# A change to a kernel

A Trainium2 kernel in Tile. Each change is traced through the code before it is run; then its result is given, and at the end why.

## The inputs

From the reference program:

~~~python
kernel_name = 'mk_conv_preact_d4_conv_nhwc256_0eda12'
~~~

The reference program's inputs, by name, type and shape:

~~~text
x: float32 [8, 32, 32, 256]
L0_conv_Wq: float32 [256, 256]
L0_conv_Wk: float32 [256, 256]
L0_conv_Wv: float32 [256, 256]
L0_conv_Wo: float32 [256, 256]
L0_conv_ln_g: float32 [32]
L0_conv_ln_b: float32 [32]
L1_conv_W_up: float32 [1024, 256]
L1_conv_conv_w: float32 [512, 1, 4]
L1_conv_conv_b: float32 [512]
L1_conv_Wq: float32 [128, 4, 4]
L1_conv_Wk: float32 [128, 4, 4]
L1_conv_Wv: float32 [128, 4, 4]
L1_conv_W_i: float32 [8, 1536]
L1_conv_b_i: float32 [8]
L1_conv_W_f: float32 [8, 1536]
L1_conv_b_f: float32 [8]
L1_conv_norm_w: float32 [512]
L1_conv_skip: float32 [512]
L1_conv_W_down: float32 [256, 512]
L2_conv_qkv_w: float32 [768, 256]
L2_conv_qkv_b: float32 [768]
L2_conv_proj_w: float32 [256, 256]
L2_conv_proj_b: float32 [256]
L2_conv_rpb: float32 [8, 13, 13]
L3_conv_w_qkv: float32 [768, 256]
L3_conv_w_qn: float32 [32]
L3_conv_w_kn: float32 [32]
L3_conv_w_wp: float32 [16, 256]
L3_conv_b_wp: float32 [16]
L3_conv_w_on: float32 [256]
L3_conv_w_out: float32 [256, 256]
~~~

## The kernel

This version passes the check below. Parts that the changes do not touch are left out, as marked.

~~~python
import math
import numpy as np
import concourse.bacc as bacc
import concourse.bass as bass
import concourse.tile as tile
from concourse import mybir
from concourse.bass_utils import run_bass_kernel_spmd
F32 = mybir.dt.float32
AF = mybir.ActivationFunctionType
ALU = mybir.AluOpType
AX = mybir.AxisListType
PSUM = bass.MemoryType.PSUM
P = 128
SIDE = 32
L = SIDE * SIDE
# ... lines 16 to 19 left out
def halves():
    return [(h, slice(h * HALF, (h + 1) * HALF)) for h in range(2)]
def shape_constants():
# ... lines 23 to 27 left out
    ).astype(f)
    same = (p[:, None] // 32 == p[None] // 32).astype(np.float64)
    k["k_hd"] = np.stack([np.eye(P) - same / 32, same / 32], 1).astype(f)
    half = (1.0 / (f(10000.0) ** np.linspace(0.0, 1.0, 16, dtype=f))).astype(f)
    angle = np.repeat(half, 2)[p % 32]
    ang = (np.arange(63, dtype=f)[None] * angle[:, None]).astype(f).astype(np.float64)
# ... lines 34 to 38 left out
    n = (s * 32.0 ** -0.5)[np.arange(8).reshape(2, 4)[:, p // 32]]
    k["k_rot"] = np.concatenate(
        [np.cos(ang), np.sin(ang) * sign, n.transpose(1, 0, 2).reshape(P, 64)], 1
    ).astype(f)
# ... lines 43 to 47 left out
    k["k_ret"] = m.reshape(HEADS, P, 60 * 32).transpose(1, 0, 2).astype(f)
    head = (p[:, None] // 64 == p[None] // 64).astype(np.float64)
# ... lines 50 to 56 left out
    ).astype(f)
    two = (p[:, None] // 64 == np.arange(2)[None]).astype(f)
    k["k_l1_sel"] = np.concatenate([two / 64, np.zeros((P, 30))], 1).astype(f)
    q, kn = np.arange(64), np.arange(NWIN)
# ... lines 61 to 63 left out
    r = np.sqrt(dr.astype(f) ** 2 + dc.astype(f) ** 2)
    win = np.stack([np.where(ok, r, 0.0), np.where(ok, 0.0, -MASK_OUT)], 1)
    k["k_win3"] = np.tile(win, (2, 1, 1)).astype(f)
    one = np.zeros((P, 32), f)
    one[:, 8] = 1.0
    k["k_sel3"] = np.concatenate(
# ... lines 70 to 75 stand in the diff
    return t.reshape(t.shape[0] // P, P, t.shape[1]).transpose(1, 0, 2)
def _cols(v):
    return np.asarray(v).reshape(-1, P).T
def layouts(inputs):
    i = {n: np.asarray(v) for n, v in inputs.items()}
    x = i["x"]
    a = {}
    a["x"] = x.reshape(-1, C).T.reshape(2, P, -1).transpose(1, 0, 2)
# ... lines 84 to 88 left out
    a["l1_par"] = np.concatenate(
        [i["L1_conv_conv_w"].reshape(4, P, 4).transpose(1, 0, 2)]
        + [_cols(i["L1_conv_" + n])[:, :, None] for n in ("conv_b", "skip")],
        2,
    )
    a["l1_blk"] = np.stack(
        [i["L1_conv_W" + n].reshape(4, P, 4).transpose(1, 0, 2) for n in "qkv"], 1
# ... lines 96 to 99 left out
    for q in range(2):
        nw[:, q, q] = i["L1_conv_norm_w"].reshape(4, 2, 64)[:, q]
    a["l1_nw"] = nw.reshape(P, P)
# ... lines 103 to 105 left out
    a["l2_par"] = np.concatenate([_cols(qkv_b), _cols(i["L2_conv_proj_b"])], 1)
    idx = near_index()
    rpb = i["L2_conv_rpb"].reshape(HEADS, -1)
    a["l2_rpb"] = np.where(idx[:, None] >= 0, rpb[:, idx].transpose(1, 0, 2), MASK_OUT).astype(
        rpb.dtype
    )
    a["l3_qkv"] = _wt(i["L3_conv_w_qkv"])
    a["l3_out"] = _wt(i["L3_conv_w_out"])
    a["l3_wp"] = _wt(i["L3_conv_w_wp"])
    a["l3_bwp"] = i["L3_conv_b_wp"]
# ... lines 116 to 122 stand in the diff
    def __init__(self, nc, pool, images, a):
        self.nc, self.pool, self.images = nc, pool, images
        idg = pool.tile([P, 2, P], F32, name="idg")
        nc.sync.dma_start(idg, a["k_id"])
        self.ident = idg[:, 0, :]
        self.g8 = idg[:, 1, :]
        self.mhalf = pool.tile([P, 2], F32, name="mhalf")
        nc.vector.memset(self.mhalf, -0.5)
        self.ring = None
# ... lines 132 to 135 left out
class GroupNorm:
    def __init__(self, K, n_img, by=1.0):
        self.K, self.pool, self.by = K, K.pool, by
        self.gn = K.pool.tile([P, n_img, 2, 2], F32, name="gn", bufs=4)
# ... lines 140 to 150 left out
    def mean(self, b, later=None):
        nc, mv, gm = self.K.nc, self.t[b], self.gn[:, b, 1]
        q = self.pool.tile([P, 2], F32, name="gn_q", bufs=2)
        ps = self.K.ring("gn_ps")
        nc.tensor.matmul(ps[:, 0:2], self.K.g8, mv[:, :, 0], start=True, stop=True)
        self.t[b] = q
        def rest():
            nc.vector.tensor_copy(gm, ps[:, 0:2])
            nc.vector.tensor_sub(q, mv[:, :, 0], ps[:, 0:2])
            for c in range(2):
                qc = q[:, c : c + 1]
                nc.vector.tensor_scalar(qc, qc, qc, mv[:, c, 1:2], ALU.mult, ALU.add)
# ... lines 163 to 166 left out
    def root(self, b, later=None):
        nc, rs = self.K.nc, self.gn[:, b, 0]
        ps = self.K.ring("gn_ps")
        nc.tensor.matmul(ps[:, 0:2], self.K.g8, self.t.pop(b), start=True, stop=True)
        def rest():
            nc.vector.tensor_scalar(rs, ps[:, 0:2], 1e-5, self.by, ALU.add, ALU.mult)
            nc.gpsimd.tensor_tensor(rs, rs, self.K.mhalf[:, 0:2], ALU.pow)
        rest() if later is None else later.append(rest)
    def shift(self, b):
        for c in range(2):
            gm = self.gn[:, b, 1, c : c + 1]
            self.K.nc.vector.tensor_scalar(
                gm, gm, self.gn[:, b, 0, c : c + 1], -1.0, ALU.mult, ALU.mult
            )
    def apply(self, eng, b, c, out, x):
        rs, gm = self.gn[:, b, 0, c : c + 1], self.gn[:, b, 1, c : c + 1]
        eng.tensor_scalar(out, x, rs, gm, ALU.mult, ALU.add)
class First:
    def __init__(self, K, src, n_img, a, by=1.0):
        self.K, self.src, self.a = K, src, a
        self.gn = GroupNorm(K, n_img, by)
# ... lines 188 to 215 left out
class First1(First):
# ... lines 217 to 219 left out
    def early(self):
# ... lines 221 to 224 left out
        full, ps = {}, {}
# ... lines 226 to 237 left out
        def spread(c):
            bm3 = self.k4[:, 1].rearrange("p (n o) -> p n o", o=4)
            for s in range(3):
                nc.gpsimd.tensor_mul(
                    full[c % 2][:, s].rearrange("p (n o) -> p n o", o=4),
                    self.blk[:, s, c, :].unsqueeze(1).to_broadcast([P, 32, 4]), bm3,
                )
        def products(c):
            f, p = full[c % 2], K.ring("prep_ps")
# ... lines 247 to 255 left out
        def take(c):
            p = ps.pop(c)
            nc.vector.tensor_scalar(self.bdg[:, c], p[:, 0:P], 0.125, None, ALU.mult)
# ... lines 259 to 264 left out
        for c in range(4):
            units += [lambda c=c, f=f: f(c) for f in (spread, products, take)]
# ... lines 267 to 271 left out
class First3(First):
# ... lines 273 to 278 left out
    def early(self):
        nc, a, pool = self.K.nc, self.a, self.K.late
        def loads():
            self.bwp = pool.tile([P, 16], F32, name="bwp")
            nc.sync.dma_start(self.bwp, a["l3_bwp"].partition_broadcast(P))
            self.sel = pool.tile([P, 64], F32, name="sel3")
            nc.sync.dma_start(self.sel, a["k_sel3"])
            self.spread = pool.tile([P, 2, P], F32, name="spread")
            nc.sync.dma_start(self.spread[:, 0], a["k_spread"])
            nc.sync.dma_start(self.spread[:, 1], a["k_spread"])
            self.won = pool.tile([P, 2, P], F32, name="won")
            nc.sync.dma_start(
                self.won.rearrange("p a b -> p (a b)"), a["l3_qkn"].partition_broadcast(P)
# ... lines 292 to 294 left out
            self.win = pool.tile([P, 2, NWIN], F32, name="win3")
# ... lines 296 to 298 left out
        def factors():
            won, spread = self.won, self.spread
            nc.vector.tensor_scalar(self.bwp, self.bwp, 0.5, None, ALU.mult)
            nc.gpsimd.tensor_scalar(self.wo, self.wo, 0.5, None, ALU.mult)
            nc.vector.tensor_mul(won[:, 0], won[:, 0], won[:, 1])
            nc.vector.scalar_tensor_tensor(
# ... lines 305 to 316 stand in the diff
            self.gn.shift(0)
            self.xq = self.K.big("xq")
        by_blocks(self.K.nc, self.gn, 0, c, self.xq, self.x)
def blocks(t):
    return t.rearrange("p (i c j) -> p c i j", c=4, j=8)
# ... lines 322 to 326 left out
def image_parts(x):
    return [[x[:, c, hs] for _, hs in halves()] for c in range(2)]
# ... lines 329 to 332 left out
    def add(self, at, unit):
        self.units.append((at, self.last, unit))
        self.last += 1
# ... lines 336 to 344 left out
def layer0(tc, K, src, dst, n_img, a, first):
    nc = tc.nc
    with tc.tile_pool(name="l0c", bufs=1) as cp, tc.tile_pool(
        name="l0w", bufs=1
    ) as wk, tc.tile_pool(name="l0p", bufs=1, space=PSUM) as pp:
# ... lines 350 to 354 left out
        ones = cp.tile([P, 32], F32, name="ones32")
# ... lines 356 to 370 left out
        nc.vector.memset(ones, 1.0)
# ... lines 372 to 374 left out
        nc.vector.tensor_scalar(wm, wm, 1.0 / 32, None, ALU.mult)
        for k in range(2):
            nc.vector.tensor_sub(
                wv[:, k].rearrange("p (h d) -> p h d", h=HEADS), w2[:, k],
                wm[:, k].unsqueeze(2).to_broadcast([P, HEADS, 32]),
# ... lines 380 to 389 left out
        xn, v, qk, hT, nm, dn, turned = ({} for _ in range(7))
        fill = Fillers()
        K.ring = lambda name: pair(name)[:, 0, :]
        gn = GroupNorm(K, n_img)
        def normed(b):
            gn.shift(b)
            xn[b] = wk.tile([P, 2, L], F32, name="xn")
            for c in range(2):
                gn.apply(nc.gpsimd, b, c, xn[b][:, c, :], x[b][:, c, :])
        def values(b, u):
# ... lines 400 to 402 left out
            for t in range(2):
                tok = slice((2 * u + t) * P, (2 * u + t + 1) * P)
# ... lines 405 to 409 left out
            nc.scalar.copy(
                v[b][:, 2 * u : 2 * u + 2, :].rearrange("p t c -> p (t c)"), ps
            )
        def project(b, s, c, h):
            if h == 0:
                turned[0] = wk.tile([P, L], F32, name="sh")
                turned[1] = wk.tile([P, L], F32, name="xc")
            sh, xc = turned[0], turned[1]
            ps = pair("qk_ps")[:, 0]
            hs = slice(h * HALF, (h + 1) * HALF)
            for kc in range(2):
                nc.tensor.matmul(
                    ps, w[:, s, kc, c * P : (c + 1) * P], xn[b][:, kc, hs],
                    start=kc == 0, stop=kc == 1,
                )
            nc.vector.stream_shuffle(sh[:, hs], ps, [i ^ 1 for i in range(32)])
            nc.scalar.copy(xc[:, hs], ps)
            if h == 0:
                return
            d = wk.tile([P, L], F32, name=f"qk{s}{c}")
            qk[b, s, c] = d
            nc.gpsimd.tensor_mul(v3(sh), v3(sh), hankel(63))
            nc.gpsimd.tensor_mul(v3(xc), v3(xc), hankel(0))
            if s == 1:
                nc.gpsimd.tensor_add(d, xc, sh)
            else:
                nc.gpsimd.tensor_add(xc, xc, sh)
                o = 126 + 32 * c
                nc.gpsimd.tensor_mul(
                    v3(d), v3(xc), rot[:, o : o + 32].unsqueeze(2).to_broadcast([P, 32, 32])
                )
        def tail(b, c):
            m, d = nm.pop((b, c)), dn.pop((b, c))
# ... lines 443 to 448 left out
            def var():
                ps = pair("var_ps")
                for h, hs in halves():
                    nc.tensor.matmul(ps[:, h], hd[:, 1, :], sq[:, hs], start=True, stop=True)
# ... lines 453 to 455 left out
            def norm(h):
                hs = slice(h * HALF, (h + 1) * HALF)
                nc.vector.tensor_mul(sq[:, hs], m[:, h], sq[:, hs])
# ... lines 459 to 463 left out
        def output(b, m, h):
            ps = pair("o_ps")[:, 0]
            hs = slice(h * HALF, (h + 1) * HALF)
            for kc in range(2):
                nc.tensor.matmul(
                    ps, w[:, 2, kc, m * P : (m + 1) * P], hT[b][:, kc, hs],
                    start=kc == 0, stop=kc == 1,
                )
            d = x[b][:, m, hs]
# ... lines 473 to 477 left out
        def prepare(b):
            n = 32 * b
            for i in range(4):
                fill.add(
                    n + (0, 1, 3, 4)[i],
                    lambda s=1 - i // 2, h=i % 2: project(b, s, 1, h),
                )
            if b == 0 and n_img > 1:
                x[1] = load(1)
                measure(1, 6)
            if b + 2 < n_img:
# ... lines 489 to 492 left out
            if b + 1 < n_img:
                fill.add(n + 15, lambda: normed(b + 1))
                for i in range(4):
                    fill.add(
                        n + (17, 18, 20, 21)[i],
                        lambda s=1 - i // 2, h=i % 2: project(b + 1, s, 0, h),
# ... lines 499 to 505 left out
        def follow(nx):
            n = 32 * n_img
# ... lines 508 to 517 left out
        quads = [
            (b, c, h, kb)
            for b in range(n_img)
# ... lines 521 to 525 left out
        def scores(n):
            b, c, h, kb = quads[n]
            o = (28 - 4 * kb) * 32 + HALF * h
            for i in range(2):
                s = pair("s")
                for j in (2 * i, 2 * i + 1):
                    g = slice(32 * j, 32 * j + 32)
# ... lines 533 to 542 left out
        def sums(n):
# ... lines 544 to 546 left out
            for j in range(4):
                g = slice(32 * j, 32 * j + 32)
                nc.tensor.matmul(
                    acc["sm"][g, :], ones, ea[n, j // 2][:, j % 2, :],
# ... lines 551 to 567 left out
        def nums(n):
# ... lines 569 to 571 left out
            for j in range(4):
                g = slice(32 * j, 32 * j + 32)
                vc = slice(c * P + 32 * j, c * P + 32 * j + 32)
# ... lines 575 to 579 left out
            if kb == 7:
                if h == 0:
                    nm[b, c] = wk.tile([P, 2, HALF], F32, name="nm", bufs=2)
                nc.scalar.copy(nm[b, c][:, h], acc["num"])
        engines = {mybir.EngineType.PE, mybir.EngineType.DVE, mybir.EngineType.Activation}
        with tc.manual_schedule(engines=engines):
# ... lines 586 to 588 left out
            normed(0)
            for s in (1, 0):
                for h in range(2):
                    project(0, s, 0, h)
            for u in range(4):
                values(0, u)
            N = len(quads)
            if K.next:
                follow(K.next)
            for n in range(N + 2):
                if n % 32 == 0 and n < N:
                    prepare(n // 32)
                if n < N:
# ... lines 602 to 605 left out
                if 1 <= n <= N:
                    nums(n - 1)
                if n < N:
# ... lines 609 to 611 left out
NCH = 4
DH = 64
def layer1(tc, K, src, dst, n_img, a, first):
    nc = tc.nc
    NS = 2 * n_img
    GRP = min(4, n_img)
# ... lines 618 to 620 left out
    ) as cp:
        banks = {}
        def ring(name):
            pool, n = banks["m"]
            return pool.tile([P, HALF], F32, tag="m", name=name, bufs=n)
        K.ring = ring
        x, xm, xa, sz, conv = ({} for _ in range(5))
# ... lines 628 to 637 left out
        x[0], wup, bdg, bdv, gw = first.x, first.wup, first.bdg, first.bdv, first.gw
        par = const("par", "l1_par")
        gbias = const("gbias", "l1_gb")
        sel = const("sel", "k_l1_sel")
# ... lines 642 to 651 left out
        gn = first.gn
        def normed(s):
            if s % 2 == 0:
                gn.shift(s // 2)
            for c in range(2):
                gn.apply(nc.gpsimd, s // 2, c, seg(s)[:, c], seg(s)[:, c])
# ... lines 658 to 660 left out
        NG = n_img // GRP
# ... lines 662 to 666 left out
        def up(s, m):
            ps = ring("up_ps")
# ... lines 669 to 674 left out
        def project(s, c):
            if c == 0:
                new = wk.tile([P, 4, 3 + HALF], F32, name="xm", bufs=2)
                if s % 2 == 0:
                    nc.gpsimd.memset(new[:, :, 0:3], 0.0)
                else:
                    nc.gpsimd.tensor_copy(new[:, :, 0:3], xm[s - 1][:, :, HALF:])
                xm[s] = new
                xa[s] = wk.tile([P, 4, HALF], F32, name="xa", bufs=3)
            nc.scalar.copy(xm[s][:, c, 3:], up(s, c))
            if c == 3:
                nc.sync.dma_start(xmd[s], xm[s][:, :, 3:])
        def convolve(s, c):
# ... lines 688 to 693 left out
            for k in range(1, 4):
                nc.vector.scalar_tensor_tensor(
                    ps, xm[s][:, c, k : k + HALF], par[:, c, k : k + 1], ps,
                    ALU.mult, ALU.add,
                )
        def silu_a(s, c):
            nc.scalar.activation(xa[s][:, c], conv.pop((s, c)), AF.Silu)
            if c == 3:
                nc.sync.dma_start(xad[s], xa[s])
        def silu_z(s, c):
# ... lines 704 to 706 left out
            if c == 3:
                nc.sync.dma_start(szd[s], sz.pop(s))
        def gates(s):
            ps = ring("gate_ps")[:, 0:P]
# ... lines 711 to 734 left out
        def rows(i, temp, table):
# ... lines 736 to 779 left out
            def exps():
                table()
                for k in ("sp", "f", "lc"):
                    nc.scalar.activation(q[k], q[k], AF.Exp)
                nc.sync.dma_start(rowd[i][1], q["sp"])
                nc.sync.dma_start(rowd[i][2], q["lc"])
# ... lines 786 to 807 left out
        N = NCH * NS
# ... lines 809 to 900 left out
        ) as pp, tc.tile_pool(
            name="l1g", bufs=1, space=PSUM, reuse_waits="tile"
        ) as gp, tc.manual_schedule(engines={E.PE, E.Activation, E.DVE, E.Pool}):
# ... lines 904 to 909 left out
            for b in range(1, n_img):
# ... lines 911 to 918 left out
                at(u + 1, normed, 2 * b + 1)
# ... lines 920 to 930 left out
            for u in range(4 * NS + 3):
                s, c = divmod(u, 4)
                if s < NS:
                    project(s, c)
# ... lines 935 to 945 left out
        ) as sp_, tc.manual_schedule(engines={E.PE, E.Activation, E.DVE, E.Pool}):
# ... lines 947 to 962 left out
            def scores(n):
                s = n // NCH
                sc = [ring(f"sc{p}").rearrange("p (c n) -> p c n", c=4) for p in range(2)]
                for c in range(4):
                    for p in range(2):
                        hp = slice(64 * p, 64 * p + 64)
# ... lines 969 to 975 left out
            def within(n):
                s, t = n // NCH, n % NCH
                first = n % (2 * NCH) == 0
                nb = sums[:, t // 2, (t % 2) * P : (t % 2) * P + P]
                pn = ring("num_ps").rearrange("p (c n) -> p c n", c=4)
                num[n] = pn
                d, vt = dt.pop(n), values[n % 2]
                for p in range(2):
                    one = hot[:, 32 - p : 64 - p]
                    for c in range(4):
                        nc.tensor.matmul(
                            nb[32 * c : 32 * c + 32], one, d[:, c, p],
                            start=p == 0, stop=first and p == 1, skip_group_check=True,
                        )
                for c in range(4):
                    for p in range(2):
                        nc.tensor.matmul(
                            pn[64 * p : 64 * p + 64, c], vt[:, c, p, 0:DH], d[:, c, p],
                            start=c == 0, stop=first and c == 3, skip_group_check=True,
                        )
            def across(n):
                s, t = n // NCH, n % NCH
                first = n % (2 * NCH) == 0
                pn = num.pop(n)
                if not first:
                    old, q = states[n % 2], gr.pop(n)
# ... lines 1002 to 1017 left out
                nc.scalar.copy(num[s, "s"][:, :, tok(n)], pn)
                nc.scalar.activation(sq[s][:, :, tok(n)], pn, AF.Square)
                if t % 2:
                    h = slice((t // 2) * 2 * P, (t // 2) * 2 * P + 2 * P)
                    m, ps = nrow[s][:, h], sums[:, t // 2]
                    nc.vector.tensor_max(m, lows[s % 2][:, h], ps)
                    nc.vector.scalar_tensor_tensor(m, ps, -1.0, m, ALU.mult, ALU.max)
            def decay(n):
                if 0 < n % (2 * NCH) < 2 * NCH - 1:
                    s, t = n // NCH, n % NCH
                    decayed[n] = wk.tile([P, 4, 130], F32, name="decayed")
                    e = rb[s][:, :, t * P + P - 1 : t * P + P].to_broadcast([P, 4, 130])
                    nc.gpsimd.tensor_mul(decayed[n], states[n % 2], e)
            def update(n):
# ... lines 1032 to 1034 left out
                first = n % (2 * NCH) == 0
                w, vt, new = xaw.pop(n), values[n % 2], states[(n + 1) % 2]
                ps = ring("kv_ps").rearrange("p (c d) -> p c d", c=4)
# ... lines 1038 to 1044 left out
                if first:
                    for p in range(2):
                        hp = slice(64 * p, 64 * p + 64)
# ... lines 1048 to 1052 left out
                dc = decayed.pop(n)
                for p in range(2):
                    hp = slice(64 * p, 64 * p + 64)
                    o = slice(66 * p, 66 * p + DH)
                    nc.vector.tensor_add(new[hp, :, o], dc[hp, :, o], ps[hp, :, 0:DH])
                o = slice(DH, DH + 2)
# ... lines 1059 to 1064 left out
            def spread_rows(s, w):
                m = nrow[s][:, w]
                ps = ring("var_ps")[:, 0 : w.stop - w.start]
                for c in range(4):
                    nc.tensor.matmul(
                        ps[32 * c : 32 * c + 32], sel, sq[s][:, c, w], start=True, stop=True
# ... lines 1071 to 1074 left out
            def finish(s, i, w):
                ps = [ring("bc_ps")[:, 0 : w.stop - w.start] for _ in range(2)]
                for j in range(2):
                    r = slice(64 * i + 32 * j, 64 * i + 32 * j + 32)
                    nc.tensor.matmul(ps[j], bcw[r], nrow[s][r, w], start=True, stop=True)
                for j in range(2):
# ... lines 1081 to 1083 left out
                    nc.vector.scalar_tensor_tensor(
                        h, xa[s][:, c, w], par[:, c, 5:6], ps[j], ALU.mult, ALU.add
                    )
                    nc.gpsimd.tensor_mul(h, h, sz[s][:, c, w])
            def down(s, m, w):
                ps = ring("dn_ps")[:, 0 : w.stop - w.start]
# ... lines 1090 to 1103 left out
            for s in range(NS - 1):
                n, w = NCH * (s + 1), slice(0, HALF)
# ... lines 1106 to 1111 left out
            s, w = NS - 1, [slice(0, 2 * P), slice(2 * P, HALF)]
            at(N - 2, 1, squared, s, w[0])
            at(N - 2, 2, spread_rows, s, w[0])
            at(N - 1, 2, finish, s, 0, w[0])
# ... lines 1116 to 1119 left out
            ):
                at(N, 0, f, s, *args)
            def units(n, k):
                for f in todo.pop((n, k), []):
# ... lines 1124 to 1148 left out
            for n in range(N):
                if n + 4 < N:
# ... lines 1151 to 1153 left out
                if n + 1 < N:
                    queries(n + 1)
                units(n, 0)
                if n + 1 < N:
# ... lines 1158 to 1164 left out
                if n + 1 < N:
# ... lines 1166 to 1170 left out
                if n + 2 < N:
                    masked(n + 2)
                if K.next:
                    follow(N - n)
            units(N, 0)
NWIN = 14 * 14
# ... lines 1177 to 1185 left out
        self.np = self.parts[0][1] * nc
# ... lines 1187 to 1229 left out
class Stream:
    def __init__(self, K, wk, pp, pairs, n_img, ebufs):
        self.nc, self.K, self.wk, self.pp = K.nc, K, wk, pp
        self.pairs = pairs
        self.groups = [(b, c, t) for b in range(n_img) for c in range(2) for t in pairs]
# ... lines 1235 to 1241 left out
        self.slots = at
    def ring(self, name):
        return self.pp.tile([P, HALF], F32, tag="m", name=name, bufs=8)
    def prob(self, n):
        if n not in self.e:
            self.e[n] = self.wk.tile([P, 4, NWIN], F32, name="e", bufs=self.ebufs)
        return self.e[n]
    def scores(self, n, bias, scale):
        nc = self.nc
        b, c, t = self.groups[n]
        s = [self.ring(f"s{j}") for j in range(4)]
        q, k = self.q[b, c], self.k[b, c]
        for g in range(2):
            for j in range(4):
                ch = slice(32 * j, 32 * j + 32)
# ... lines 1257 to 1262 left out
        e = self.prob(n)
        self.mx[n] = self.wk.tile([P, 4], F32, name="mx", bufs=self.ebufs)
        for j in range(4):
            nc.vector.tensor_tensor_reduce(
                e[:, j, self.lead : self.lead + t.nk], in0=s[j][:, : t.nk], in1=bias(n, j), scale=scale,
                scalar=3.0e38, op0=ALU.add, op1=ALU.min,
                accum_out=self.mx[n][:, j : j + 1],
            )
    def probs(self, n):
        t = self.groups[n][2]
        mx = self.mx.pop(n)
        su = self.wk.tile([P, 4], F32, name="su", bufs=4)
        p = self.e[n][:, :, self.lead : self.lead + t.nk]
        for j in range(4):
            self.nc.scalar.activation(
                p[:, j], p[:, j], AF.Exp, scale=-1.0, bias=mx[:, j : j + 1],
                accum_out=su[:, j : j + 1],
            )
        self.nc.vector.reciprocal(su, su)
        self.nc.gpsimd.tensor_mul(p, p, su.unsqueeze(2).to_broadcast([P, 4, t.nk]))
    def turn(self, n, copies):
# ... lines 1284 to 1286 left out
        e = self.e.pop(n)
        pts = self.wk.tile([P, 2, HALF], F32, name="pts", bufs=3)
        self.pts[n] = pts
        for i in range(2):
            ps = self.ring("pt")
# ... lines 1292 to 1299 left out
    def values(self, n):
# ... lines 1301 to 1304 left out
        pts = self.pts.pop(n)
        v, at = self.v[b, c], self.slot[t]
        o = self.ring("o")
# ... lines 1308 to 1327 left out
    def value_unit(self, strip, dst, pairs, copy):
        ps = self.ring("vt")
        n, w = 0, pairs[0].np
        for t in pairs:
            src = strip(t.col)
            for g in range(2):
                for r0, nr, used in t.parts:
                    r = t.krs[g] + r0
                    self.nc.tensor.transpose(
                        ps[:w, n * P : n * P + P],
                        src[:, r * t.nc : (r + nr) * t.nc], self.K.ident,
                    )
                    n += 1
        at = self.slot[pairs[0]]
        copy(
            dst[:w, at : at + n, :], ps[:w, : n * P].rearrange("p (s c) -> p s c", c=P)
        )
class DiscStream(Stream):
    ROW = 14
# ... lines 1347 to 1353 stand in the diff
        self.nc.gpsimd.memset(self.tiles[i], 0.0)
    def tile(self, n):
        return self.tiles[n % self.ebufs]
    def prob(self, n):
        return self.tile(n)[:, :, self.ROW : self.ROW + NWIN]
    def scores(self, n):
        b, c, t = self.groups[n]
        s = [self.ring(f"s{j}") for j in range(4)]
        q, k = self.q[b, c], self.k[b, c]
        for g in range(2):
            for j in range(4):
                ch = slice(32 * j, 32 * j + 32)
                self.nc.tensor.matmul(
                    grid(s[j][64 * g : 64 * g + 64, :NWIN], self.ROW),
# ... lines 1368 to 1372 left out
    def logits(self, n):
        s, e = self.s.pop(n), self.prob(n)
        self.mx[n] = self.wk.tile([P, 4], F32, name="mx", bufs=self.ebufs)
        for j in range(4):
            self.nc.vector.tensor_tensor_reduce(
                e[:, j], in0=s[j][:, :NWIN], in1=e[:, j], scale=MASK_SCALE,
                scalar=3.0e38, op0=ALU.add, op1=ALU.min,
                accum_out=self.mx[n][:, j : j + 1],
# ... lines 1381 to 1396 stand in the diff
        ps = self.ring("pt")
        for j in range(2):
            for k in range(2):
                at = (2 * j + k) * P
                self.nc.tensor.transpose(
# ... lines 1402 to 1406 left out
    def values(self, n):
        b, c, t = self.groups[n]
        pts = self.pts.pop(n)
        v, at = self.v[b, c], 5 * t.col + t.rows[0]
        o = self.ring("o")
# ... lines 1412 to 1426 left out
    def value_unit(self, strips, dst, u):
        ps = self.ring("vt")
        for i in range(4):
            col, r = divmod(4 * u + i, 5)
            self.nc.tensor.transpose(
                ps[: self.PART, i * P : i * P + P],
# ... lines 1433 to 1439 stand in the diff
def layer2(tc, K, src, dst, n_img, a, first):
    nc = tc.nc
    sc = 32.0**-0.5
    pairs, nbias = near_pairs()
    with tc.tile_pool(name="l2c", bufs=1, reuse_waits="tile") as cp, tc.tile_pool(
        name="l2w", bufs=1, reuse_waits="tile"
    ) as wk, tc.tile_pool(name="l2p", bufs=1, space=PSUM, reuse_waits="tile") as pp:
        st = Stream(K, wk, pp, pairs, n_img, 4)
        K.ring = st.ring
        x, xr, vT = {}, {}, {}
# ... lines 1450 to 1452 left out
        x[0], w = first.x, first.w
# ... lines 1454 to 1460 left out
        nc.vector.tensor_scalar(par[:, 0:2], par[:, 0:2], -sc, None, ALU.mult)
        gn = first.gn
        def normed(b, c):
            if c == 0:
                gn.shift(b)
            gn.apply(nc.gpsimd, b, c, x[b][:, c], x[b][:, c])
        def project(b, s, c, h):
            if h == 0:
                d = wk.tile([P, L], F32, name="qkv"[s] + "T", bufs=3 if s < 2 else 2)
                cur[s] = d
                if s == 0:
                    st.q[b, c] = d
                elif s == 1:
                    st.k[b, c] = grid(d, SIDE)
                else:
                    vT[b, c] = d
            d = cur[s]
            ps = st.ring("qkv_ps")
            for kc in range(2):
                o = s * C + c * P
                nc.tensor.matmul(
                    ps, w[:, kc, o : o + P], x[b][:, kc, h * HALF : (h + 1) * HALF],
                    start=kc == 0, stop=kc == 1,
                )
            bs = par[:, 2 * s + c : 2 * s + c + 1]
            if s == 0:
                nc.scalar.activation(
                    d.rearrange("p (c i j) -> p i c j", c=4, j=8)[:, 16 * h : 16 * h + 16],
                    ps.rearrange("p (i c j) -> p i c j", c=4, j=8),
                    AF.Identity, bias=bs, scale=-sc,
                )
                return
            d = d[:, h * HALF : (h + 1) * HALF]
            if s == 1:
                nc.scalar.activation(d, ps, AF.Identity, bias=bs)
                return
            nc.vector.tensor_scalar(d, ps, bs, None, ALU.add)
            if h == 1:
                t = wk.tile([P, 1600], F32, name="strips")
                strips[b, c] = t
                v = vT.pop((b, c))
                def cols(off, step, n):
                    x = v[:, off : off + 1]
                    return bass.AP(x.tensor, x.offset, [x.ap[0], [step, 2], [SIDE, SIDE], [1, n]])
                nc.gpsimd.tensor_copy(
                    t[:, 0:704].rearrange("p (s i j) -> p s i j", s=2, j=11), cols(0, 21, 11)
                )
                nc.gpsimd.tensor_copy(
                    t[:, 704:].rearrange("p (s i j) -> p s i j", s=2, j=14), cols(5, 8, 14)
                )
        def negated(h):
            if h < 2:
                nc.scalar.activation(bias[:, h], bias[:, h], AF.Copy, scale=-1.0)
            else:
                nc.gpsimd.tensor_scalar(bias[:, h], bias[:, h], -1.0, None, ALU.mult)
        cur, strips = {}, {}
# ... lines 1517 to 1519 left out
        def vturn(b, c, u):
            if u == 0:
                st.v[b, c] = wk.tile([P, st.slots, P], F32, name="v", bufs=2)
            def strip(col):
                o, n = soff[col]
                return strips[b, c][:, o : o + n]
            st.value_unit(strip, st.v[b, c], vunits[u], nc.scalar.copy)
        def output(b, m, h):
            if m == 0 and h == 0:
                xr[b] = load(wk.tile([P, 2, L], F32, name="xr", bufs=2), b)
            hs = slice(h * HALF, (h + 1) * HALF)
            ps = st.ring("pr_ps")
            for kc in range(2):
                nc.tensor.matmul(
                    ps, wp[:, kc, m * P : (m + 1) * P], st.o[b, kc][:, hs],
                    start=kc == 0, stop=kc == 1,
                )
            nc.vector.scalar_tensor_tensor(
                xr[b][:, m, hs], ps, par[:, 6 + m : 7 + m], xr[b][:, m, hs],
                ALU.add, ALU.add,
            )
            if m == 1 and h == 1:
                nc.sync.dma_start(dst[:, :, b * L : (b + 1) * L], xr.pop(b))
        fill = Fillers()
        def prepare(b):
            if b:
# ... lines 1546 to 1549 left out
                for c in range(2):
                    fill.add(16 * b - 9.5 + c / 2, lambda c=c: normed(b, c))
            units = []
            for c in range(2):
                for s in (2, 0, 1):
                    for h in range(2):
                        units.append(lambda s=s, c=c, h=h: project(b, s, c, h))
# ... lines 1557 to 1562 left out
        N = len(st.groups)
        E = mybir.EngineType
        with tc.manual_schedule(engines={E.PE, E.Activation, E.DVE, E.Pool}):
            for b in range(n_img):
# ... lines 1567 to 1570 left out
            if K.next:
                nx, n = K.next, 16 * n_img
# ... lines 1573 to 1593 left out
            for n in range(N + 2):
                if n + 1 < N:
                    front(n + 1)
                if n < N:
                    st.probs(n)
                fill.emit(n)
                if 1 <= n <= N:
                    st.turn(n - 1, [nc.scalar.copy, nc.vector.tensor_copy])
# ... lines 1602 to 1604 left out
PADW = SIDE + 6
MASK_SCALE = 5000.0
def layer3(tc, K, src, dst, n_img, a, first):
    nc = tc.nc
    pairs = disc_pairs()
    with tc.tile_pool(name="l3c", bufs=1, reuse_waits="tile") as cp, tc.tile_pool(
        name="l3w", bufs=1, reuse_waits="tile"
    ) as wk, tc.tile_pool(name="l3p", bufs=1, space=PSUM, reuse_waits="tile") as pp:
        x, xq, vT, disc, xr, fac, sqs = {}, {}, {}, {}, {}, {}, {}
# ... lines 1614 to 1616 left out
        xq[0], w = first.xq, first.w
        kpad = [cp.tile([P, PADW, PADW], F32, name=f"kp{i}") for i in range(3)]
        strips = cp.tile([P, 4, PADW + 2, 14], F32, name="strips")
        for t in (kpad[0], strips):
            nc.gpsimd.memset(t, 0.0)
        st = DiscStream(K, wk, cp, pp, pairs, n_img, 9)
# ... lines 1623 to 1629 stand in the diff
            if c == 0:
                gn.shift(b)
                xq[b] = K.big("xq")
            by_blocks(nc, gn, b, c, xq[b], x[b])
        def part(t):
            return t.rearrange("p (c i j) -> p c i j", c=2, j=8)
        def dest(J, s, h):
            b, c = divmod(J, 2)
            if s == 0:
                return part(st.q[b, c][:, h * HALF : (h + 1) * HALF])
            if s == 1:
                o = 3 + 16 * h
                return st.k[b, c][:, 3 : 3 + SIDE, o : o + 16].rearrange(
                    "p i (c j) -> p c i j", j=8
                )
            return blocks(vT[b, c])[:, 2 * h : 2 * h + 2]
# ... lines 1646 to 1649 left out
        def project(J, s, h):
            b, c = divmod(J, 2)
            if h == 0:
                if s == 0:
                    st.q[b, c] = wk.tile([P, L], F32, name="qT", bufs=3)
                elif s == 1:
                    st.k[b, c] = kpad[J % 3]
                else:
                    vT[b, c] = wk.tile([P, L], F32, name="vT", bufs=5)
            ps = st.ring("qkv_ps")
            for kc in range(2):
                o = s * C + c * P
                nc.tensor.matmul(
                    ps, w[:, kc, o : o + P], xq[b][:, kc, h * HALF : (h + 1) * HALF],
                    start=kc == 0, stop=kc == 1,
                )
            th = half_silu(ps)
            def rest():
                d = dest(J, s, h)
                if s == 0:
                    q = st.q[b, c][:, h * HALF : (h + 1) * HALF]
                    nc.vector.scalar_tensor_tensor(q, th, 1.0, ps, ALU.add, ALU.mult)
                for k in range(2 if s else 0):
                    nc.vector.scalar_tensor_tensor(
                        d[:, k], part(th)[:, k], 1.0, part(ps)[:, k], ALU.add, ALU.mult
                    )
                if s == 2:
                    return
                if h == 0:
                    sqs[s] = wk.tile([P, L], F32, name="sq", bufs=4)
                sq = sqs[s][:, h * HALF : (h + 1) * HALF]
                nc.gpsimd.tensor_mul(part(sq), d, d)
            return rest
        def discs(b, u):
            if u == 0:
                disc[b] = wk.tile([P, 8, 16], F32, name="disc", bufs=2)
            ps = st.ring("wp_ps")
            for i in range(4):
                tok = slice((4 * u + i) * P, (4 * u + i + 1) * P)
# ... lines 1689 to 1693 left out
            def rest():
                d = disc[b][:, 4 * u : 4 * u + 4, :]
                nc.vector.tensor_add(
                    d, ps.rearrange("p (t g) -> p t g", g=P)[:, :, 0:16],
                    bwp.unsqueeze(1).to_broadcast([P, 4, 16]),
# ... lines 1699 to 1701 left out
                nc.vector.scalar_tensor_tensor(d, th, 1.0, d, ALU.add, ALU.mult)
# ... lines 1703 to 1705 left out
                nc.vector.tensor_scalar(wd, wd, md / 2, md / 2 + 0.5, ALU.mult, ALU.add)
                nc.vector.tensor_scalar(sp, sp, 9.5 / 4, 10.5 / 4, ALU.mult, ALU.add)
                nc.vector.scalar_tensor_tensor(wd, wd, -1.0, sp, ALU.mult, ALU.mult)
            return rest
        def soft(n):
            b, c, t = st.groups[n]
            i, e = pairs.index(t), st.prob(n)
# ... lines 1713 to 1718 left out
        def masked(n):
            e = st.prob(n)
            nc.gpsimd.tensor_add(e, e, win[:, 1].unsqueeze(1).to_broadcast([P, 4, NWIN]))
        def roots(J, b):
            ps = st.ring("ms_ps")
            heads = J < 2 * n_img
            for s in (0, 1):
                for h in range(2):
                    if heads:
                        i = 32 * (2 * s + h)
                        nc.tensor.matmul(
                            ps[i : i + 32], sel[:, 0:32], sqs[s][:, h * HALF : (h + 1) * HALF],
                            start=True, stop=b is None or s == 1, skip_group_check=True,
                        )
            for c in range(2):
                for h in range(2):
                    if b is not None:
                        nc.tensor.matmul(
                            ps[32 * h : 32 * h + 32], sel[:, 32:64],
                            sqs["o", c][:, h * HALF : (h + 1) * HALF],
                            start=c == 0 and not heads, stop=c == 1, skip_group_check=True,
                        )
            n = P if heads else 64
            r = wk.tile([P, HALF], F32, name="fac", bufs=2)
            nc.scalar.preload_act_table_set("natural_log_exp_and_others")
# ... lines 1744 to 1756 stand in the diff
            v = grid(vT[b, c], SIDE)
            for out, first, step, n in ((3, 0, 21, 11), (560, 5, 8, 14)):
                i, o = v[:, 0:1, first : first + 1], strips[:, 0:1, 4:5, 0:1]
                ostep = 3 * 560 - 3 if n == 11 else 560
                nc.gpsimd.tensor_copy(
                    bass.AP(o.tensor, o.offset + out, [o.ap[0], [ostep, 2], [14, SIDE], [1, n]]),
                    bass.AP(i.tensor, i.offset, [i.ap[0], [step, 2], [SIDE, SIDE], [1, n]]),
                )
        def vturn(J, u):
# ... lines 1766 to 1783 stand in the diff
            ps = st.ring("out_ps")
            for kc in range(2):
                nc.tensor.matmul(
                    ps, wo[:, kc, m * P : (m + 1) * P], st.o[b, kc][:, hs],
                    start=kc == 0, stop=kc == 1,
                )
            y = half_silu(ps)
            def rest():
                nc.vector.scalar_tensor_tensor(y, y, 1.0, ps, ALU.add, ALU.mult)
                r = xr.pop((b, m, h))
# ... lines 1794 to 1801 left out
        fill = Fillers()
        def plan_chunk(J):
            n, (b, c) = 8 * J, divmod(J, 2)
            if J == 0:
                return
# ... lines 1807 to 1815 stand in the diff
            if b:
                fill.add(n - 27.5, lambda: load(b))
                for i in range(4):
                    fill.add(
                        max(n - 23.5, -3) + i / 2,
                        lambda i=i: gn.stats(b, image_parts(x[b]), i),
                    )
# ... lines 1823 to 1838 stand in the diff
                fill.add(at, lambda i=i: output(b, i // 2, i % 2))
# ... lines 1840 to 1849 stand in the diff
            for u in range(5):
                at = 8 * J + (-2, -1.5, -1, -0.5, 1.5)[u]
                fill.add(at, lambda J=J, u=u: vturn(J, u))
        N = len(st.groups)
        later = []
# ... lines 1855 to 1858 left out
        def finish():
            while later:
                later.pop(0)()
        def start():
            units(-11)
            rest = [discs(0, 0), discs(0, 1), project(0, 1, 0)]
            rest[0]()
            rest[2]()
            r = project(0, 1, 1)
# ... lines 1868 to 1870 left out
            for h in range(2):
                project(0, 0, h)()
            soft(1)
            rest = [project(0, 2, h) for h in range(2)]
            for f in rest:
                f()
# ... lines 1877 to 1884 stand in the diff
            for t in kpad[1:]:
                nc.gpsimd.memset(t, 0.0)
        E = mybir.EngineType
        with tc.manual_schedule(engines={E.PE, E.Activation, E.DVE, E.Pool}):
            start()
            for n in range(-4, N + 3):
                if 0 <= n + 3 < N:
                    b, c, t = st.groups[n + 3]
# ... lines 1893 to 1900 stand in the diff
                if 0 <= n - 2 < N:
                    st.turn(n - 2, 0)
                finish()
                if 1 < n + 5 < N:
                    soft(n + 5)
                if 0 <= n < N:
                    st.divide(n)
                units(n + 0.5)
                if 0 <= n - 2 < N:
                    st.turn(n - 2, 1)
                finish()
                if 0 <= n - 3 < N:
                    st.values(n - 3)
                if 1 < n + 5 < N:
                    masked(n + 5)
            for n in range(N + 3, N + 32):
# ... lines 1917 to 1920 left out
def body(tc, a, out, layers=LAYERS):
    nc = tc.nc
    n_img = a["x"].shape[2] // L
# ... lines 1924 to 1927 left out
    with tc.tile_pool(name="base", bufs=1) as bp, tc.tile_pool(name="images", bufs=1) as ip:
        K = Base(nc, bp, ip, a)
        first = {}
        for i, layer in enumerate(layers):
            if layer in kinds:
                kind, by = kinds[layer]
                first[i] = kind(K, x[i], n_img, a, by)
        if 0 in first:
            with tc.tile_pool(name="firstp", bufs=1, space=PSUM) as pp:
                K.ring = lambda name: pp.tile([P, HALF], F32, tag="m", name=name, bufs=2)
                first[0].alone()
        def run(i):
            K.next = first.get(i + 1)
            layers[i](tc, K, x[i], x[i + 1], n_img, a, first.get(i))
# ... lines 1942 to 1946 left out
def kernel(**inputs):
# ... lines 1948 to 1959 left out
    y = y.transpose(1, 0, 2).reshape(C, -1).T.reshape(-1, SIDE, SIDE, C)
    return np.ascontiguousarray(y)
~~~

## The check

Each version is built for the chip and then run in the instruction-level simulator with its race detector on. The run must end, and the outputs must be finite and agree with the reference within bounds. A version can fail by a data race, a semaphore race, a deadlock, NaN or inf, wrong values, a read of memory that it has not written, or a refusal by the build. The simulator fills memory that was never written with NaN and refuses most reads of bytes that still belong to an earlier tile. Tile gives a tile its slot at its first write; tiles of one tag take their slots in the order in which the code first writes them, while other ready work may be reordered; a deadlock over slots is found when the kernel is built.

## Change 1, to the kernel above

~~~diff
--- before.py
+++ after.py
@@ -70,6 +70,7 @@
         [(p[:, None] // 32 == np.arange(32)[None]) / 32.0, one / 256.0], 1
     ).astype(f)
     k["k_spread"] = (p[:, None] % 32 == p[None] // 32).astype(f)
+    k["k_one8"] = np.tile(p[:, None] % 32 == 8, (1, P)).astype(f)
     return {n: np.ascontiguousarray(v) for n, v in k.items()}
 def _wt(w):
     t = np.asarray(w).T
@@ -116,7 +117,7 @@
     a["l3_qkn"] = np.concatenate(
         [np.tile(i["L3_conv_w_" + n], 4) for n in ("qn", "kn")]
     )
-    a["l3_on"] = i["L3_conv_w_on"].reshape(2, P)
+    a["l3_on"] = _cols(i["L3_conv_w_on"])
     a.update(shape_constants())
     return {n: np.ascontiguousarray(v) for n, v in a.items()}
 class Base:
@@ -305,12 +306,9 @@
                 spread[:, 0], won[:, 0], -(32.0**-0.5) / MASK_SCALE, spread[:, 0],
                 ALU.mult, ALU.mult,
             )
-            nc.vector.memset(won, 0.0)
         def weight():
-            for h in range(2):
-                nc.sync.dma_start(
-                    self.won[32 * h + 8 : 32 * h + 9], a["l3_on"].unsqueeze(0)
-                )
+            nc.sync.dma_start(self.won[:, 0], a["k_one8"])
+            nc.sync.dma_start(self.won[:, 1, 0:2], a["l3_on"])
         return [loads, factors, weight]
     def norm(self, c):
         if c == 0:
@@ -1347,7 +1345,7 @@
     PART = 8 * ROW
     def __init__(self, K, wk, cp, pp, pairs, n_img, ebufs):
         super().__init__(K, wk, pp, pairs, n_img, ebufs)
-        self.slots, self.s = 20, {}
+        self.slots, self.s, self.su = 20, {}, {}
         shape = [P, 4, 2 * self.PART]
         self.tiles = [cp.tile(shape, F32, name=f"e{i}") for i in range(ebufs)]
     def clear(self, i):
@@ -1381,16 +1379,16 @@
             )
     def exps(self, n):
         mx, e = self.mx.pop(n), self.prob(n)
-        self.su = self.wk.tile([P, 4], F32, name="su", bufs=4)
+        su = self.su[n] = self.wk.tile([P, 4], F32, name="su", bufs=4)
         for j in range(4):
             self.nc.scalar.activation(
                 e[:, j], e[:, j], AF.Exp, scale=-1.0, bias=mx[:, j : j + 1],
-                accum_out=self.su[:, j : j + 1],
+                accum_out=su[:, j : j + 1],
             )
     def divide(self, n):
-        e = self.prob(n)
-        self.nc.vector.reciprocal(self.su, self.su)
-        self.nc.gpsimd.tensor_mul(e, e, self.su.unsqueeze(2).to_broadcast([P, 4, NWIN]))
+        e, su = self.prob(n), self.su.pop(n)
+        self.nc.vector.reciprocal(su, su)
+        self.nc.gpsimd.tensor_mul(e, e, su.unsqueeze(2).to_broadcast([P, 4, NWIN]))
     def turn(self, n, i):
         if i == 0:
             self.pts[n] = self.wk.tile([P, 2, HALF], F32, name="pts", bufs=2)
@@ -1433,7 +1431,7 @@
                 strips[:, col, 8 * r : 8 * r + 8].rearrange("p i j -> p (i j)"),
                 self.K.ident,
             )
-        self.nc.scalar.copy(
+        return lambda: self.nc.vector.tensor_copy(
             dst[: self.PART, 4 * u : 4 * u + 4, :],
             ps[: self.PART, :].rearrange("p (s c) -> p s c", c=P),
         )
@@ -1623,7 +1621,8 @@
         for i in range(3):
             st.clear(i)
         K.ring = st.ring
-        bwp, sel, spread, won = first.bwp, first.sel, first.spread, first.won
+        bwp, sel, spread = first.bwp, first.sel, first.spread
+        ones, on = first.won[:, 0], first.won[:, 1, 0:2]
         wo, win, eps = first.wo, first.win, first.eps
         gn = first.gn
         def normed(b, c):
@@ -1744,13 +1743,15 @@
             nc.scalar.activation(r[:n], ps[:n], AF.Ln, bias=eps[:n])
             nc.scalar.activation(r[:n], r[:n], AF.Exp, scale=-0.5)
             fac[J] = r
-        def head_scale(J, s, h):
-            g = slice(32 * (2 * s + h), 32 * (2 * s + h) + 32)
-            ps = st.ring("fac_ps")
-            nc.tensor.matmul(ps, spread[g, s], fac[J][g], start=True, stop=True)
+        def head_scale(J, s):
+            ps = [st.ring("fac_ps") for _ in range(2)]
+            for h in range(2):
+                g = slice(32 * (2 * s + h), 32 * (2 * s + h) + 32)
+                nc.tensor.matmul(ps[h], spread[g, s], fac[J][g], start=True, stop=True)
             def rest():
-                d = dest(J, s, h)
-                nc.vector.tensor_mul(d, d, part(ps))
+                for h in range(2):
+                    d = dest(J, s, h)
+                    nc.vector.tensor_mul(d, d, part(ps[h]))
             return rest
         def in_strips(J):
             b, c = divmod(J, 2)
@@ -1766,18 +1767,21 @@
             b, c = divmod(J, 2)
             if u == 0:
                 st.v[b, c] = wk.tile([P, st.slots, P], F32, name="v", bufs=2)
-            st.value_unit(strips, st.v[b, c], u)
+            return st.value_unit(strips, st.v[b, c], u)
         def tail_sq(b, c):
             sqs["o", c] = wk.tile([P, L], F32, name="sq", bufs=4)
             nc.gpsimd.tensor_mul(sqs["o", c], st.o[b, c], st.o[b, c])
-        def tail_scale(J, b, c, h):
+        def tail_scale(J, b, h):
             g, hs = slice(32 * h, 32 * h + 32), slice(h * HALF, (h + 1) * HALF)
             ps = st.ring("fac_ps")
-            nc.tensor.matmul(ps, won[g, c], fac[J][g], start=True, stop=True)
+            nc.tensor.matmul(ps, ones[g], fac[J][g], start=True, stop=True)
             def rest():
-                d = st.o[b, c][:, hs]
-                nc.vector.tensor_mul(d, d, ps)
-                nc.gpsimd.tensor_add(d, d, vT[b, c][:, hs])
+                for c in range(2):
+                    d = st.o[b, c][:, hs]
+                    nc.vector.scalar_tensor_tensor(
+                        d, d, on[:, c : c + 1], ps, ALU.mult, ALU.mult
+                    )
+                    nc.gpsimd.tensor_add(d, d, vT[b, c][:, hs])
             return rest
         def output(b, m, h):
             hs = slice(h * HALF, (h + 1) * HALF)
@@ -1807,9 +1811,10 @@
             for i in range(4):
                 s, h = 1 - i // 2, i % 2
                 fill.add(n - 12 + i / 2, lambda s=s, h=h: project(J, s, h))
-                fill.add(n - 6 + i / 2, lambda s=s, h=h: head_scale(J, s, h))
-            fill.add(n - 7.5, lambda: project(J, 2, 0))
-            fill.add(n - 7, lambda: project(J, 2, 1))
+            for s in range(2):
+                fill.add(n - 5 - s, lambda s=s: head_scale(J, s))
+            fill.add(n - 8.5, lambda: project(J, 2, 0))
+            fill.add(n - 8, lambda: project(J, 2, 1))
             fill.add(n - 6, lambda: in_strips(J))
         def plan_image(b):
             n = 16 * b
@@ -1823,16 +1828,12 @@
                 fill.add(max(n - 21, -1), lambda: gn.mean(b, later))
                 fill.add(max(n - 19, 1), lambda: gn.root(b, later))
                 for c in range(2):
-                    fill.add(n - 13.5 + c / 2, lambda c=c: normed(b, c))
+                    fill.add(n - 15 + c / 2, lambda c=c: normed(b, c))
                 for u in range(2):
                     fill.add(n - 10 + u / 2, lambda u=u: discs(b, u))
             for c in range(2):
                 fill.add(n + 19 + c, lambda c=c: tail_sq(b, c))
-                for h in range(2):
-                    fill.add(
-                        n + 30 + c + h / 2,
-                        lambda c=c, h=h: tail_scale(2 * b + 4, b, c, h),
-                    )
+                fill.add(n + 30 + c, lambda c=c: tail_scale(2 * b + 4, b, c))
             for i in range(4):
                 at = n + 32 + (1.5, 7, 7.5, 9.5)[i]
                 fill.add(at - 3, lambda i=i: reload(b, i // 2, i % 2))
@@ -1840,10 +1841,10 @@
         for J in range(2 * n_img + 3):
             b, c = divmod(J, 2)
             t = b - 2 if c == 0 and b >= 2 else None
+            if J < 2 * n_img:
+                plan_chunk(J)
             if J and (J < 2 * n_img or t is not None):
                 fill.add(8 * J - 8, lambda J=J, t=t: roots(J, t))
-            if J < 2 * n_img:
-                plan_chunk(J)
         for b in range(n_img):
             plan_image(b)
         for J in range(2 * n_img):
@@ -1877,8 +1878,8 @@
             masked(0)
             roots(0, None)
             in_strips(0)
-            for i in range(4):
-                head_scale(0, 1 - i // 2, i % 2)()
+            for s in (1, 0):
+                head_scale(0, s)()
             masked(1)
             for i in range(3, 9):
                 st.clear(i)
@@ -1893,8 +1894,8 @@
                     if t is pairs[0]:
                         st.o[b, c] = wk.tile([P, L], F32, name="oT", bufs=5)
                     st.scores(n + 3)
-                if 0 <= n < N:
-                    st.exps(n)
+                if 0 <= n + 1 < N:
+                    st.exps(n + 1)
                 units(n)
                 if 0 <= n + 3 < N:
                     st.logits(n + 3)
~~~

### Trace

1. The diff in order.
 - `k_one8`: a new [128,128] DRAM constant.
 - `l3_on`: becomes [128,2].
 - `factors`: loses the memset of `won`. `weight` now loads `won[:, 0]` and `won[:, 1, 0:2]`.
 - `su`: becomes a dictionary keyed by group, tag "su" with 4 slots.
 - `value_unit`: returns a deferred VectorE copy out of a "vt" ring bank.
 - `ones` and `on`: become views of `won`.
 - `head_scale`: handles both halves with two "m" banks. `tail_scale` uses one bank for both c.
 - Filler times: projections of s=2 move to n-8.5 and n-8, head scales to n-5-s, `normed` to n-15 and n-14.5, and tail scales to n+30 and n+31.
 - `roots` is added after `plan_chunk`, and `exps` runs one group ahead.

2. Constant layout. `np.tile(p[:, None] % 32 == 8, (1, P))` is [128,128] with rows 8, 40, 72 and 104 equal to one. `ones[g]` is [32,128], and the matmul with `fac[J][g]` broadcasts row 32h+8. The `one[:, 8]` column in `k_sel3` puts the tail mean in that row. `_cols` puts channel c*128+p at [p, c], which is the old `reshape(2, P)` value at [c, p]. The values agree.

3. Are the bytes of `won` written before use? `weight` fills all of `won[:, 0]` and two columns of `won[:, 1]`, and nothing else is read afterwards. The DMAs overwrite `won` after `factors` has read it, and Tile orders that WAR.

4. Operands of the new tail operation. `scalar_tensor_tensor(d, d, on[:, c : c + 1], ps, mult, mult)` has an SBUF input, a [P,1] fp32 scalar and a single PSUM input. The Trainium skill's PSUM page allows VectorE at most one tensor input from PSUM, so this is legal. GpSimd only touches `d` and `vT`, both in SBUF.

5. Softmax order. Step n=-3 does `logits(0)`, step -1 does `exps(0)`, and step 0 does `exps(1)` and then `divide(0)`. With a single `self.su`, `divide(0)` would take group 1's sums, but `self.su.pop(n)` keeps the right tile. Two su tiles live in four slots. For a middle trip, n=20: exps(21), logits(23), divide(20). At the end `0 <= n + 1 < N` stops at n=N-2, and divide(N-1) still finds su[N-1].

6. Deferred vt copies. The last one for chunk J is at 8J+1.5 and is drained by the second `finish()` of step 8J+1. `values(8J)` comes at step 8J+3. `in_strips(J+1)` is at 8J+2, after the transposes. The return value is collected like that of `project`; the `units` lines are left out.

7. Chunk timings for J=1 (n=8): projections of s=1 and s=0 at -4 to -2.5, s=2 at -0.5 and 0, `roots` at 0, head scales at 2 (s=1) and 3 (s=0), and `scores(8)` at step 5. All are in time. The vT slot reuse: chunk 2b+5 allocates at 16b+31.5, while the last tail scale of image b is at 16b+31 and is drained by the first `finish()` of that step. That closes.

8. Ring banks: `scores(n+3)` holds four until `logits(n+3)`. At a step such as 16b+30, units(n) adds vt, a tail and a discs bank, giving seven. At a head-scale step two are added, giving six, plus whatever small units share the step. The visible timings stay within eight.

9. `normed` was at n-13.5 and n-13 and is now at n-15 and n-14.5. Is the root ready for every image? The root unit is at `max(n - 19, 1)`.
 - Image 2, n=32: root at 13, normed at 17. A `finish()` runs in between.
 - Image 1, n=16: root at max(-3, 1) = 1, normed(1,0) at 16-15 = 1. These are the same key.
 The earlier time was 2.5, a step later.

10. Order inside key 1. `fill.add` stores `(at, self.last, unit)`, and the root is added before normed, so the root unit runs first and normed next, in the same `units(1)`. `gn.root(b, later)` issues the g8 matmul and then executes `rest() if latter is None else later.append(rest)` with `later` given (the code spells it `later`). So neither `tensor_scalar(rs, ps[:, 0:2], 1e-5, ...)` nor the `pow` has been traced.

11. What drains `later`? Only `finish()`, whose first call in step 1 is after `units(n)` and `logits`. The bodies of `emit` and `units` are left out, but a drain inside `units` would leave the separate `finish` calls with nothing to do.

12. normed(1,0) then calls `gn.shift(1)`, which multiplies `gm` by `self.gn[:, 1, 0, c : c + 1]`, the `rs` pair for image 1. The only writer of those bytes in the printed code is the postponed rest of `root`. `mean`'s rest, due at -1, has written `gm` by then. `by_blocks` follows in the same unit and also takes this rs for c=0.

13. Are those rs bytes possibly old data? `gn` comes from `K.pool` with `bufs=4`, and the printed code makes one in layer0 and one per `First`. Four layers need at most four tiles, so layer 3's tile is not a reused slot, and its image 1 rs bytes are untouched. They hold the NaN fill. Tile sees a read followed by a write and orders it as WAR, which preserves the wrong order without any race.

14. Propagation. gm for both c becomes NaN times a value, hence NaN. normed(1,1) at 1.5 gets a good rs but a NaN gm. All of xq[1] becomes NaN, and then q, k and v of image 1. The clamps `max(..., -3)`, `-1` and `1` matter only for image 1, which indicates that more than one image per core is run; the count itself is in lines not printed. With one image the path would not exist.

15. Weighing. The constants, the scale rewrite, the su dictionary and the deferred copies close. The fault is deterministic: image 1's shift is traced ahead of its reciprocal root. No space or operand refusal is visible, and the printed order gives no cycle. The bytes are never written, and the simulator serves them as NaN, so the forecast is NaN on the way to the output. A report as an unwritten read is the second possibility.

Verdict before the run: it produces NaN or inf (chance of passing: 6 in 100).

### Result

The version read memory that it had not written, or went out of bounds.

~~~text
RuntimeError: Attempt to read data for sbuf tensor gn_72 (id: 10) accessed memory that's uninitialized
~~~

## Trying a fix

Steps 9 to 13 of the trace found this fault. In `gn_72`, the GroupNorm tile named `gn`, `gn.shift(1)` reads image 1's `rs` at key 1, before `finish()` runs the deferred rest of `root`. The simulator refused the unwritten read instead of letting NaN reach the output.

~~~diff
--- before.py
+++ after.py
@@ -1829,5 +1829,5 @@
                 fill.add(max(n - 19, 1), lambda: gn.root(b, later))
                 for c in range(2):
-                    fill.add(n - 15 + c / 2, lambda c=c: normed(b, c))
+                    fill.add(max(n - 15, 1.5) + c / 2, lambda c=c: normed(b, c))
                 for u in range(2):
                     fill.add(n - 10 + u / 2, lambda u=u: discs(b, u))
~~~

Image 1's `normed` moves to 1.5 and 2. The first `finish()` of step 1 lies between `units(1)` and `units(1.5)`, so `rs` is written first. The first projection from `xq[1]` is at 4 and `discs(1, 0)` at 6, both later. Later images keep `n - 15`, four steps behind `root`. No tile or bank is added. The remaining risk is a second fault in the moved fillers, likely small because their visible slot and bank counts close. Chance of passing: 86 in 100.

The patched version passed the check.

The pass confirms that putting a `finish()` between image 1's `root` and `normed` cures the fault. The program was not run on a chip. The patch gives up only half a step of the move, 1.5 and 2 in place of 1 and 1.5; image 1 is still earlier than the old 2.5 and 3.

## Why change 1 failed

The deciding rule comes from the code's order: a deferred `rest` must be drained by `finish()` before its reader is traced. Tile follows the order in which the code issues accesses, so a write issued later only waits for the read. Before the change, `n - 13.5` put image 1's `normed` at 2.5, after both `finish()` calls of step 1.

A chip would be harmed too (not run): `shift` would multiply by whatever the SBUF bytes held, and image 1 would be normalised wrongly.

The trace in hindsight. The cause was right, but the kind of failure was not: NaN was expected, while the simulator refused the read first. Steps 9 to 12 decided it, and the patched version's pass agrees with them.

Step 15, "the simulator serves them as NaN": false, because the run stopped at the read with "accessed memory that's uninitialized".

Step 8, "units(n) adds vt, a tail and a discs bank, giving seven": false, because `discs` falls at 16b+22 and 16b+38, so key 16b+30 shows vt and tail, giving six.

Step 10, "rest() if latter is None": a misquotation that the step itself corrects; the code has `later`.

Steps 6 and 11 rested on left-out bodies of `units` and `emit`, and step 14 on a guessed image count. The result bears out the path for image 1 and the missing drain. No second fault showed.

To carry over. When a unit is moved earlier in a filler schedule, evaluate both time formulas for every image, clamps included, and check that the deferred writer runs before its reader. A reader that is not itself deferred needs a `finish()` in between, and order within one key is not enough for it; a reader deferred after the writer in the same list keeps its place behind it.
